# A change to a kernel

A Trainium2 kernel in raw Bass. Each change is traced through the code before it is run; then its result is given, and at the end why.

## The inputs

From the reference program:

~~~python
kernel_name = 'mk_conv_preact_d2_conv_nchw512_r2_0f2770'
~~~

The reference program's inputs, by name, type and shape:

~~~text
x: float32 [2, 256, 32, 32]
L0_conv_norm_w: float32 [256]
L0_conv_norm_b: float32 [256]
L0_conv_in_proj_w: float32 [1024, 256]
L0_conv_conv_w: float32 [512, 1, 4]
L0_conv_conv_b: float32 [512]
L0_conv_x_proj_w: float32 [48, 512]
L0_conv_dt_proj_w: float32 [512, 16]
L0_conv_dt_proj_b: float32 [512]
L0_conv_A_log: float32 [512, 16]
L0_conv_D: float32 [512]
L0_conv_out_proj_w: float32 [256, 512]
L1_conv_qkv_w: float32 [768, 256]
L1_conv_dw_w: float32 [768, 1, 5, 5]
L1_conv_pw_w: float32 [96, 8, 8]
L1_conv_proj_w: float32 [256, 512]
L1_conv_bn_gamma: float32 [256]
L1_conv_bn_beta: float32 [256]
L1_conv_bn_mean: float32 [256]
L1_conv_bn_var: float32 [256]
~~~

## The kernel

This version passes the check below. Parts that the changes do not touch are left out, as marked.

~~~python
import itertools
from contextlib import ExitStack
import concourse.bass as bass
from concourse import mybir
ALU = mybir.AluOpType
ACT = mybir.ActivationFunctionType
F32 = mybir.dt.float32
BF16 = mybir.dt.bfloat16
P = 128
B = 2
C = 256
CT = C // P
HW = 32
L = HW * HW
HALF = 512
DI = 512
# ... lines 17 to 20 left out
KC = 4
# ... lines 22 to 24 left out
QN = 4
# ... lines 26 to 29 left out
HD = 8
PATCH_W = 4
EDGE = 2
AROWS = HW // 2 + EDGE
ACOLS = HW // PATCH_W + 1
# ... lines 35 to 42 left out
PADW = HW + 4
# ... lines 44 to 51 left out
def mamba_attention_kernel(nc, a, out):
    with ExitStack() as ctx:
# ... lines 54 to 57 left out
        X = sb("X", [P, B, CT, L])[:, :, :, :]
        arena = sb("arena", [P, 20480])
        mid = sb("mid", [P, 20608])
        def view(t, at, *shape):
# ... lines 62 to 66 left out
            return t[:, at:at + n].rearrange(pat, **dict(zip(names, shape)))
        XG = X
        SQ = view(arena, 0, B, CT, L)
        RS = view(arena, 8192, B, L)
        XDB = view(arena, 16384, B, HALF)
# ... lines 72 to 74 left out
        XC = view(mid, 0, NG, L)
# ... lines 76 to 87 left out
        PATCH = tuple(view(arena, 8 * AREA * s, 2, PATCH_W, AROWS, ACOLS) for s in range(2))
# ... lines 89 to 91 left out
        TAPW = view(arena, 18560, GROUPS, ROWBLOCKS, 2, PATCH_W)
# ... lines 93 to 101 left out
        QR = (view(mid, 4096, 4, L), view(mid, 16512, 4, L))
# ... lines 103 to 117 left out
        FOLDED = ((win_rest[:, 0:C], win_rest[:, C:]), (view(mid, 0, 4, C)[:, 0], view(mid, 0, 4, C)[:, 1]),
# ... lines 119 to 143 left out
        APROD = sb("APROD", [P, HW, HW])
        PS = ctx.enter_context(nc.psum_tensor("PS", [P, 8, HALF], F32))
        def pair(k):
            return PS[:, 2 * k:2 * k + 2, :].rearrange("p a b -> p (a b)")
        def bank(k, c):
            return PS[:, 2 * k + c, :]
# ... lines 150 to 166 left out
        def tapped(t, q):
            at = taps_at + HD * HD * t + q
            step = list(wpr_flat.ap[0])
            return bass.AP(wpr_flat.tensor, at, [step, [1, PATCH_W], [1, WINDOW]])
# ... lines 171 to 185 left out
        def project_bank(v):
            return bank(0, v % 2)
# ... lines 188 to 223 left out
        names = """ld_dwq pwq_rd tap_rd mx_ps mq_rd ld_x_b0 ld_x_b1 ld_cst ld_cols ld_win ld_xp ld_dtw ld_taps st_taps ld_mix ld_pw ld_tap ld_w1 ld_x1 ld_c0 ld_c1 ld_dt0 ld_dt1 ld_dt2 ld_dt3 ld_sel ld_wo ld_g0 ld_g1 ld_g2 ld_g3 st_d0 st_d1 st_d2 ld_q0 ld_q1 ld_q2 raw_rd inv_rd inv_ps wpr_rd c_st dt_st0 dt_st1 dt_st2 dt_st3 dt_st4 dt_st5 dt_st6 dt_st7 cleared
# ... lines 225 to 231 left out
            tap_mv wt_rd cv_ps cv_rd vk_ps ks_rd ksum_rd vkb_rd vkt_rd gw_ps gw_rd den_ps den_ln den_rd bc_ps o_rd pr_ps pr_rd st_out""".split()
        S = {n: sem(n) for n in names}
# ... lines 234 to 240 left out
        PAIR_USERS = ("z0 x6 V3 z1 xd1 z4 tr5 tr6 y0".split(),
# ... lines 242 to 244 left out
        LEFT_BY_HEAD = (("ln_lnv", 4), ("ln_lnv", 2), ("ld_cst", 16), ("ln_cent", 4))
        def pair_of(what, i):
            return next(k for k, users in enumerate(PAIR_USERS) if f"{what}{i}" in users)
        def freed(what, i):
            k = pair_of(what, i)
            at = PAIR_USERS[k].index(f"{what}{i}")
            if at == 0:
                name, value = LEFT_BY_HEAD[k]
                return S[name], value
            last = PAIR_USERS[k][at - 1]
# ... lines 255 to 269 left out
        def _(sp):
# ... lines 271 to 274 left out
            sp.wait_ge(S["cleared"], 3)
# ... lines 276 to 279 left out
            sp.wait_ge(S["cleared"], 4)
# ... lines 281 to 284 left out
            def spread_weights():
                sp.wait_ge(S["ld_taps"], 16 * QT)
                for t in range(QT):
                    for c in range(2):
                        for y in range(2):
                            sp.dma_start(tap_rows[c, t * P:(t + 1) * P, PATCH_W * y:PATCH_W * y + PATCH_W, :], tapped(t, HD * y + PATCH_W * c)).then_inc(S["st_taps"], 16)
# ... lines 291 to 294 left out
            def load_dt(k, g, n, two):
                b, h = divmod(k, 2)
                tiles = slice(2 * two, 2 * two + 2)
# ... lines 298 to 305 left out
            def store_c(b):
                sp.wait_ge(S["xd_rd"], 2 * b + 2)
                for c in range(2):
                    sp.dma_start(c_rows[b][:, c * HALF:(c + 1) * HALF], XDB[64 * c + R + NS:64 * c + XD, b, :]).then_inc(S["c_st"], 16)
# ... lines 310 to 344 left out
            for q in range(QN * STEPS):
                s, part = divmod(q, QN)
                k = s // DT_
                for half, g, n, two in spread.get(q, ()):
                    sp.wait_ge(S["da_rd"], q)
                    if half == 2 and g == 0:
                        sp.wait_ge(S["u_ps"], STEPS // 2)
                    if half == 3 and g == 1:
                        sp.wait_ge(S["u_ps"], STEPS)
                    if half == 3 and g >= 2:
                        sp.wait_ge(S["y_rd"], 2 * DT_)
                    load_dt(half, g, n, two)
                if part == 0 and s % DT_ == 2 and 0 < k < STEPS // DT_ - 1:
                    sp.wait_ge(S["g_rd"], DT_ * k)
                    load_c(k + 1)
                if q == QN * (STEPS * 3 // 4 + 2):
                    sp.wait_ge(S["da_rd"], QN * STEPS * 3 // 4)
                    sp.dma_start(WOUT[:, :, :], a["wout"].rearrange("(t p) n -> p t n", p=P)).then_inc(S["ld_wo"], 16)
            sp.wait_ge(S["u_ps"], 2 * STEPS)
            sp.dma_start(WPR, a["wpr"].rearrange("(t p) n -> p t n", p=P)).then_inc(S["ld_w1"], 16)
            sp.wait_ge(S["y_ps"], STEPS)
            sp.dma_start(WQ, a["wq"].rearrange("(t p) n -> p t n", p=P)).then_inc(S["ld_w1"], 16)
            for b in range(B):
                sp.dma_start(X[:, b], a["x"][b].rearrange("(t p) l -> p t l", p=P)).then_inc(S["ld_x1"], 16)
            sp.dma_start(DWQ, a["dw"][0:P]).then_inc(S["ld_dwq"], 16)
            sp.dma_start(PWQ, a["pw"][0:P]).then_inc(S["ld_dwq"], 16)
            def load_taps(n):
                t = ORDER[n]
                if n:
                    sp.wait_ge(S["tap_mv"], 2 * n)
                for c in range(2):
                    sp.dma_start(TAPR[64 * c:64 * c + 64], tap_rows[c, t * P:(t + 1) * P].rearrange("(g i) r m -> (i r) g m", i=HD)).then_inc(S["ld_tap"], 16)
            def take_patches(k, half):
                n, b = MADE[k]
                slot, use = slot_of(k)
                sp.wait_ge(st_patch[slot], 16 * use + 16)
                if n >= 2:
                    sp.wait_ge(S["cv_ps"], CHUNKS * (n - 2) + 2 * half + 2)
                for c in range(2):
                    rows = patch_rows[k, c:c + P * 8 * AREA].rearrange("(g r m) -> r g m", g=GROUPS, m=AREA)
                    sp.dma_start(TAKEN[n % 2][64 * c:64 * c + 64, 8 * half:8 * half + 8, b, :], rows[:, 8 * half:8 * half + 8, :]).then_inc(ld_taken[2 * (n % 2) + half], 16)
            def store_q(q):
                n, j = divmod(q, CHUNKS)
                sp.wait_ge(S["cv_rd"], q + 1)
                for pp in range(2):
                    rows = slice(GROUPS * (2 * j + pp), GROUPS * (2 * j + pp) + GROUPS)
                    for b in range(B):
                        at = (2 * pp + b) * P
                        sp.dma_start(QR[b][rows, 2 + ORDER[n], :], TMP[q % 3][:, at:at + P]).then_inc(ld_q[q % 3], 16)
            sp.wait_ge(S["st_taps"], 16 * QT * 4)
            load_taps(0)
            for k in (0, 1, 3):
                take_patches(k, 0)
                take_patches(k, 1)
            load_taps(1)
            take_patches(4, 0)
            take_patches(4, 1)
            for n in range(2, CONVS):
                one, two = MADE.index((n, 0)), MADE.index((n, 1))
                take_patches(one, 0)
                take_patches(two, 0)
                load_taps(n)
                take_patches(one, 1)
                take_patches(two, 1)
            for j in range(CHUNKS):
# ... lines 410 to 416 stand in the diff
        def _(pool):
            pool.memset(EPSC[:, :], EPS).then_inc(S["cleared"], 1)
            pool.memset(EPSA[:, :], EPS_ATT).then_inc(S["cleared"], 1)
            pool.memset(DTW[:, :], 0.0).then_inc(S["cleared"], 1)
            pool.memset(wpr_flat[:, 0:QT * HD * HD], 0.0).then_inc(S["cleared"], 1)
            pool.memset(XDB[:, :, :], 1.0).then_inc(S["cleared"], 1)
            pool.wait_ge(S["ld_cst"], 16)
            pool.wait_ge(S["ld_cols"], 16)
            pool.tensor_tensor(DIAGD, IDENT.unsqueeze(1).broadcast_to([P, DT_, P]),
                               DD.unsqueeze(2).broadcast_to([P, DT_, P]), ALU.mult).then_inc(S["diagd_rd"], 1)
            def times_x(e):
                pool.wait_ge(S["xc_rd"], e + 1)
                pool.wait_ge(S["dt_rd"], e + 1)
                if e >= 2:
                    pool.wait_ge(S["dxt_ps"], e - 1)
                pool.tensor_tensor(DXB[:, e % 2], dt(e), XC[:, e], ALU.mult).then_inc(S["dx_rd"], 1)
            for e in range(NG):
                times_x(e)
            pool.wait_ge(S["dxt_ps"], NG - 1)
            pool.memset(mid[:, 16384 + HALF:16384 + HALF + 1], 0.0).then_inc(S["zero_d"], 1)
            for s in range(STEPS):
                b, h, nq, g = step_of(s)
                k = s // DT_
                pool.wait_ge(S["scan_rd"], 2 * s + 2)
                if h == 0:
                    pool.tensor_copy(CARRY[:, DT_ * b + g, nq, :], HB[s % 4][:, :, HALF - 1]).then_inc(S["kept"], 1)
                    pool.wait_ge(S["kept"], NQ * DT_ * b + DT_ * nq + g + 1)
                pool.wait_ge(ld_crow[k % 2], 16 * QN * (k // 2 + 1))
                pool.tensor_tensor(HB[s % 4], HB[s % 4], CROW[:, k % 2:k % 2 + 1, :].broadcast_to([P, QN, HALF]), ALU.mult).then_inc(S["g_rd"], 1)
            pool.wait_ge(S["u_ps"], 2 * STEPS)
            pool.wait_ge(S["scan_rd"], 2 * STEPS)
            pool.wait_ge(S["y_ps"], STEPS)
            def place_taps(n):
                pool.wait_ge(S["ld_tap"], 32 * (n + 1))
                if n:
                    pool.wait_ge(S["wt_rd"], 2 * ROWBLOCKS * n)
                rows = TAPR[:, :, 0:2 * ROWBLOCKS * HD - PATCH_W].rearrange("p g (k x) -> p g k x", x=PATCH_W)[:, :, ::2, :]
                for y in range(2):
                    pool.tensor_copy(TAPW[:, :, :, 1 - y, ::-1], rows[:, :, y::2, :]).then_inc(S["tap_mv"], 1)
            def mix_taps(h):
                n, half = divmod(h, 2)
                t = ORDER[n]
                shape = [P, 8, HD, HD]
                pool.wait_ge(S["tap_mv"], 2 * n + 2)
                pool.wait_ge(S["ld_pw"], 32)
                if h >= 2:
                    pool.wait_ge(S["cv_ps"], 2 * (h - 1))
                for y in range(ROWBLOCKS):
                    pool.tensor_tensor(WCONV[h % 2][:, :, y], TAPW[:, 8 * half:8 * half + 8, y].rearrange("p g y x -> p g (y x)").unsqueeze(2).broadcast_to(shape),
                                       PWR[:, GROUPS * t + 8 * half:GROUPS * t + 8 * half + 8, :].unsqueeze(3).broadcast_to(shape), ALU.mult).then_inc(S["wt_rd"], 1)
            place_taps(0)
            mix_taps(0)
            mix_taps(1)
            pool.wait_ge(S["op_ps"], UNITS)
            edges = arena[:, 0:2 * 8 * AREA]
            by_pixel = edges.rearrange("p (k a b) -> p k a b", a=AROWS, b=ACOLS)
            for row in (0, AROWS - 1):
                pool.memset(by_pixel[:, :, row, :], 0.0).then_inc(S["pad_zero"], 1)
            by_row = edges.rearrange("p (k x a b) -> p k x a b", x=PATCH_W, a=AROWS, b=ACOLS)
            pool.memset(by_row[:, :, 0:2, 1:AROWS - 1, 0], 0.0).then_inc(S["pad_zero"], 1)
            pool.memset(by_row[:, :, 2:4, 1:AROWS - 1, ACOLS - 1], 0.0).then_inc(S["pad_zero"], 1)
            for part in (PADQ[:, 0:EDGE, :], PADQ[:, PADW - EDGE:, :], PADQ[:, EDGE:PADW - EDGE, 0:EDGE], PADQ[:, EDGE:PADW - EDGE, PADW - EDGE:]):
                pool.memset(part, 0.0).then_inc(S["pad_zero"], 1)
            pool.wait_ge(S["ld_dwq"], 32)
# ... lines 481 to 488 left out
        def _(act):
            act.dma_start(COLS[:, :], a["cols"]).then_inc(S["ld_cols"], 16)
            act.dma_start(cst[:, :, :], a["cst"]).then_inc(S["ld_cst"], 16)
# ... lines 492 to 494 left out
            act.wait_ge(S["cleared"], 2)
            def group_rstd(n):
                ph, b = divmod(n, B)
                cols = slice(CT * b, CT * b + CT)
# ... lines 499 to 502 left out
            def squares(b, c):
                part = slice(c * HALF, (c + 1) * HALF)
                for t in range(CT):
                    act.wait_ge(S["ln_cent"], 4 * b + 2 * c + t + 1)
                    act.activation(SQ[:, b, t, part], XG[:, b, t, part], ACT.Square).then_inc(S["ln_sq"], 1)
# ... lines 508 to 513 left out
            def pixel_affine(b, c):
                for t in range(CT):
                    part = XG[:, b, t, c * HALF:(c + 1) * HALF]
                    act.wait_ge(S["ln_mul"], 4 * b + 2 * c + t + 1)
                    act.activation(part, part, ACT.Identity, bias=NB[:, t:t + 1], scale=NW[:, t:t + 1]).then_inc(S["ln_aff"], 1)
            def out_rstd(u):
                part = slice(2 * u, 2 * u + 2)
                act.wait_ge(S["on_stat"], 2 * u + 2)
                act.activation(RSO[:, part], MVO[:, part, 1], ACT.Ln, bias=EPSC[:, :]).then_inc(S["on_lnv"], 1)
                act.wait_ge(S["on_lnv"], u + 1)
                act.activation(RSO[:, part], RSO[:, part], ACT.Exp, scale=-0.5).then_inc(S["on_rstd"], 1)
# ... lines 525 to 546 left out
            def take_xdbl(b):
                act.wait_ge(S["xd_ps"], b + 1)
                act.wait_ge(S["cleared"], 5)
                for c in range(2):
                    rows = slice(64 * c, 64 * c + XD)
                    act.activation(XDB[rows, b], bank(pair_of("xd", b), 0)[rows, :], ACT.Copy).then_inc(S["xd_rd"], 1)
# ... lines 553 to 636 left out
            def decay(q):
# ... lines 638 to 645 left out
                for i in (2 * p, 2 * p + 1):
                    at, first = (i - 2 * p) * HALF, 0 if h else i % 2
                    act.activation(DECAY[q % 3][:, at + first:at + HALF], DTR[2 * b + h][g][:, i, first:HALF], ACT.Exp,
# ... lines 649 to 678 left out
            def take_qkv(k):
                n, b = MADE[k]
                act.wait_ge(S["qkv_ps"], k + 1)
                src = pair(qkv_pair(k)).rearrange("p (a y b x) -> p y x a b", y=2, b=HW // PATCH_W, x=PATCH_W)
                if n == CONVS:
# ... lines 684 to 687 left out
                    for r in range(0, HW, HD):
                        act.activation(PADQ[:, EDGE + r:EDGE + r + HD, EDGE:EDGE + HW], pair(qkv_pair(k))[:, r * HW:(r + HD) * HW].rearrange("p (y x) -> p y x", x=HW), ACT.Copy).then_inc(S["pad_rd"], 1)
                    inner = PADQ[:, EDGE:EDGE + HW, EDGE:EDGE + HW].rearrange("p (a y) (b x) -> p y x a b", y=2, x=PATCH_W)
                    act.wait_ge(S["pad_rd"], 4 * k + 4)
                    q = QR[b][:, ORDER[n]].rearrange("p (y x a b) -> p y x a b", y=2, x=PATCH_W, b=HW // PATCH_W)
# ... lines 693 to 712 left out
                if is_q(n):
                    q = QR[b][:, ORDER[n]].rearrange("p (y x a b) -> p y x a b", y=2, x=PATCH_W, b=HW // PATCH_W)
# ... lines 715 to 729 left out
            def take_conv(q):
                n, j = divmod(q, CHUNKS)
                e = PIXEL_USES.index(q)
                act.wait_ge(S["tr_ps"], e + 1)
                if n >= 2:
                    act.wait_ge(S["vk_ps"], 4)
                src = bank(2, e % 2).rearrange("p (b c r) -> p b c r", b=B, r=HD)
                cols = slice(32 * j, 32 * j + 32)
                if ORDER[n] < 4:
                    act.activation(KT[:, :, 1, :, cols].rearrange("p b r c -> p b c r"), src, ACT.Relu).then_inc(S["kv_rd"], 1)
                else:
                    act.activation(VT[:, :, 1, :, j, 0:32].rearrange("p b r c -> p b c r"), src, ACT.Copy).then_inc(S["kv_rd"], 1)
            def take_mix(b):
                act.wait_ge(S["mx_ps"], b + 1)
                src = pair(0).rearrange("p (a y b x) -> p y x a b", y=2, b=HW // PATCH_W, x=PATCH_W)
                q = QR[b][:, 2 + ORDER[CONVS]].rearrange("p (y x a b) -> p y x a b", y=2, x=PATCH_W, b=HW // PATCH_W)
                for y in range(2):
                    act.activation(q[:, y], src[:, y], ACT.Relu).then_inc(S["mq_rd"], 1)
            def folded(s):
                b, w = group_of(s)
                act.wait_ge(S["gw_ps"], s + 1)
                if w % 2:
                    act.wait_ge(S["qkv_ps"], B * QT)
                act.activation(FOLDED[w][b], bank(3, s % 2)[:, 0:C], ACT.Copy).then_inc(S["gw_rd"], 1)
            def reciprocal(a):
                act.wait_ge(S["den_ps"], a + 1)
                if a:
                    act.wait_ge(S["bc_ps"], 2 * a)
                act.activation(DEN, den_bank(a), ACT.Ln, bias=EPSA[:, :]).then_inc(S["den_ln"], 1)
                act.wait_ge(S["den_ln"], a + 1)
                act.activation(DEN, DEN, ACT.Exp, scale=-1.0).then_inc(S["den_rd"], 1)
            def act_steps(steps):
                for what, i in steps:
                    if what == "qkv":
                        take_qkv(i)
                    elif what == "raw":
                        take_raw(*i)
                    elif what == "mix":
                        take_mix(i)
                    elif what == "fold":
                        folded(i)
                    elif what == "den":
                        reciprocal(i)
            take_qkv(0)
            take_qkv(1)
            group_rstd(3)
            take_raw(0, 0)
            take_raw(0, 1)
            take_raw(1, 0)
            take_raw(1, 1)
            take_qkv(2)
            take_qkv(3)
            take_raw(3, 0)
            take_raw(3, 1)
            take_qkv(4)
            act.preload_act_table_set(LN_EXP)
            take_raw(4, 0)
            take_raw(4, 1)
            take_qkv(5)
            folded(0)
            take_qkv(6)
            for n in range(CONVS):
                for j in range(CHUNKS):
                    q = CHUNKS * n + j
                    if q - 1 in PIXEL_USES:
                        take_conv(q - 1)
                    act_steps(after(n, j))
# ... lines 797 to 803 stand in the diff
                pe.matmul(bank(GN_PAIR[ph][b], 0)[:, 0:CT], GRP8, MV[:, CT * b:CT * b + CT, 0], start=True, stop=True).then_inc(S["gn_mu_ps"], 1)
            def group_var(n):
                ph, b = divmod(n, B)
                pe.wait_ge(S["gn_v"], n + 1)
                pe.matmul(bank(GN_PAIR[ph][b], 1)[:, 0:CT], GRP8, GV[:, CT * b:CT * b + CT], start=True, stop=True).then_inc(S["gn_var_ps"], 1)
            def pixel_mean(b, c):
                pe.wait_ge(S["in_out"], 6 if b else 2 * c + 2)
                for t in range(CT):
                    mm = pe.matmul(bank(MEAN_PAIR[b], c), ONES, XG[:, b, t, c * HALF:(c + 1) * HALF], start=(t == 0), stop=(t == CT - 1))
                mm.then_inc(S["ln_mu_ps"], 1)
            def pixel_var(b, c):
                pe.wait_ge(S["ln_sq"], 4 * b + 2 * c + 2)
# ... lines 816 to 823 stand in the diff
            group_var(1)
            pe.wait_ge(S["gn_rstd"], 1)
            pixel_var(0, 0)
            pixel_var(0, 1)
            pe.wait_ge(S["gn_rstd"], 2)
            pixel_mean(1, 0)
            pixel_mean(1, 1)
            def project_in(what, e):
                b, m = divmod(e, DT_)
                pe.wait_ge(*freed(what, e))
                at = m * P if what == "x" else DI + m * P
                for c in range(2):
                    pe.wait_ge(S["ln_out"], 4 * b + 2 * c + 2)
                    for t in range(CT):
                        mm = pe.matmul(bank(pair_of(what, e), c), WIN[:, t, at:at + P], XG[:, b, t, c * HALF:(c + 1) * HALF], start=(t == 0), stop=(t == CT - 1))
                mm.then_inc(S["xi_ps" if what == "x" else "zi_ps"], 1)
            def xdbl(b, t):
                if t == 0:
                    pe.wait_ge(*freed("xd", b))
                pe.wait_ge(S["xc_rd"], DT_ * b + t + 1)
                for c in range(2):
                    mm = pe.matmul(bank(pair_of("xd", b), 0)[64 * c:64 * c + XD, :], XPW[:, t, :], XC[:, DT_ * b + t, c * HALF:(c + 1) * HALF],
                                   start=(t == 0), stop=(t == DT_ - 1))
                if t == DT_ - 1:
                    mm.then_inc(S["xd_ps"], 1)
            def b_by_time(b):
                pe.wait_ge(S["xd_rd"], 2 * b + 2)
                for j in range(BLK):
                    c, at = j // 4 * 64, j % 4 * P
                    mm = pe.matmul(bank(pair_of("xd", b), j // 4)[:, j % 4 * NS:(j % 4 + 1) * NS], XDB[c:c + 64, b, at:at + P], IDENT[c:c + 64, c + R:c + R + NS], start=True, stop=True)
                mm.then_inc(S["bt_ps"], 1)
            def dt_preact(e):
                b, g = divmod(e, DT_)
                pe.wait_ge(S["xd_rd"], 2 * b + 2)
                pe.wait_ge(*freed("V", e))
                for c in range(2):
                    rows = slice(64 * c, 64 * c + 64)
                    mm = pe.matmul(bank(pair_of("V", e), c), DTW[rows, g * P:(g + 1) * P], XDB[rows, b, :], start=True, stop=True)
                mm.then_inc(S["v_ps"], 1)
            def dx_by_time(e):
                pe.wait_ge(S["dx_rd"], e + 1)
                pe.wait_ge(*freed("tr", e))
                for j in range(BLK):
                    mm = pe.transpose(bank(pair_of("tr", e), j // 4)[:, (j % 4) * P:(j % 4 + 1) * P], DXB[:, e % 2, j * P:(j + 1) * P], IDENT)
                mm.then_inc(S["dxt_ps"], 1)
            def rates_by_four():
                pe.wait_ge(*freed("rates", 0))
                pe.wait_ge(S["rate_rd"], 1)
                for i in range(QN):
                    for n in range(QN):
                        to = bank(pair_of("rates", 0), 0)[32 * n:32 * n + 32, NS * i:NS * i + NS].rearrange("p (g n) -> p g n", g=DT_)
                        mm = pe.matmul(to, IDENT[:, 32 * i:32 * i + 32], RATES.rearrange("p g (q n) -> p g n q", n=QN)[:, :, n, :], start=True, stop=True)
                mm.then_inc(S["quad_ps"], 1)
            def late_rates_by_four():
                pe.wait_ge(*freed("halves", 0))
                pe.wait_ge(S["rate_rd"], B)
                for i in range(QN):
                    for n in range(QN):
                        to = bank(pair_of("halves", 0), 0)[32 * n:32 * n + 32, NS * i:NS * i + NS].rearrange("p (g n) -> p g n", g=DT_)
                        mm = pe.matmul(to, IDENT[:, 32 * i:32 * i + 32], RATES1.rearrange("p g (q n) -> p g n q", n=QN)[:, :, n, :], start=True, stop=True)
                mm.then_inc(S["quad_ps"], 1)
            pe.wait_ge(S["ld_win"], 16)
            project_in("x", 0)
# ... lines 887 to 946 left out
            def state_sum(s, c):
                b, h, nq, g = step_of(s)
                at = c * HALF // 2
                part = slice(at, at + HALF // 2)
# ... lines 951 to 955 left out
                if nq == 1 + c:
                    for i in range(QN):
                        pe.matmul(PS[32 * i:32 * i + 32, g, part], DIAGD[:, g, 32 * i:32 * i + 32], XC[:, DT_ * b + g, h * HALF + at:h * HALF + at + HALF // 2],
                                  start=False, stop=False)
                for i in range(QN):
                    mm = pe.matmul(PS[32 * i:32 * i + 32, g, part], SUMQ[:, :], HB[s % 4][:, i, part], start=(nq == 0 and c == 0), stop=(nq == NQ - 1 and c == 1))
# ... lines 962 to 979 left out
            def out_proj(u):
                b, i = divmod(u, BLK // 2)
                pe.wait_ge(S["y_rd"], (BLOCKS if b else B) * DT_)
                for k in range(2):
                    at = (2 * i + k) * P
                    for t in range(DT_):
                        mm = pe.matmul(unit_bank(u)[:, k * C:k * C + C], XC[:, DT_ * b + t, at:at + P], WOUT[:, t, :], start=(t == 0), stop=(t == DT_ - 1))
                mm.then_inc(S["op_ps"], 1)
            def out_back(u):
# ... lines 989 to 997 left out
                for k in range(2):
                    for t in range(CT):
                        at = (2 * (i % 2) + k) * P
                        mm = pe.transpose(back_bank(c, t)[:, at:at + P], XOP[:, u, k, t * P:(t + 1) * P], IDENT)
# ... lines 1002 to 1027 left out
            def raw_by_pixel(k, half):
# ... lines 1029 to 1034 left out
                for j in range(4):
                    at = (4 * half + j) * P
                    mm = pe.transpose(bank(2, e % 2)[:, j * P:(j + 1) * P], RAW[i % 2][:, at:at + P], IDENT)
# ... lines 1038 to 1046 left out
            def conv(q):
# ... lines 1048 to 1057 left out
                for pp in range(2):
                    for y in range(ROWBLOCKS):
                        for g in range(2):
                            at = 4 * j + 2 * pp + g
                            rows = TAKEN[n % 2][:, at, :, :].rearrange("p b (a x) -> p b a x", x=ACOLS)[:, :, y:y + HW // 2, 0:HW // PATCH_W]
                            w = WCONV[half][:, at % 8, y].rearrange("p o r -> p (o r)")
                            mm = pe.matmul(bank(1, q % 2)[64 * g:64 * g + 64, 256 * pp:256 * pp + 256], w, rows, start=(y == 0), stop=(y == ROWBLOCKS - 1))
                mm.then_inc(S["cv_ps"], 1)
            def states(s):
                b, k = s % 2, s // 2 % 2
                n = s // 4 * 2 + 1
                if k == 0:
                    pe.wait_ge(S["kv_rd"], PIXEL_USES.index((MADE.index((n, b)), 1)) + 1)
                else:
                    pe.wait_ge(S["kv_rd"], PIXEL_USES.index(CHUNKS * n + CHUNKS - 1) + 1)
                if s == 0:
                    pe.wait_ge(S["gn_ln"], 2 * B)
                elif s == 1:
                    pe.wait_ge(S["wpr_rd"], 1)
                if s >= 2:
                    pe.wait_ge(S["gw_rd"], s - 1)
                for j in range(BLK):
                    for c in range(QN):
                        mm = pe.matmul(bank(3, s % 2)[32 * c:32 * c + 32, 0:33], KT[:, b, k, j, 32 * c:32 * c + 32], VT[:, b, k, j, c, :], start=(j == 0), stop=(j == BLK - 1))
                mm.then_inc(S["vk_ps"], 1)
            def fold(s):
                b, w = group_of(s)
                pe.wait_ge(S["vkt_rd"], s + 1)
                pe.wait_ge(S["ks_rd"], s + 1)
                pe.wait_ge(S["wpr_rd"], 1)
                pe.matmul(bank(3, s % 2)[:, 0:C], VKT[s % 2], WPR[:, w, :], start=True, stop=True).then_inc(S["gw_ps"], 1)
            def denominators(a):
                w = a // 2 + a % 2 * 2
                pe.wait_ge(S["ksum_rd"], 2 * a + 2)
                if a == 0:
                    pe.wait_ge(S["pad_rd"], 4 * B * QT)
                else:
                    pe.wait_ge(S["o_rd"], 4 * a)
                if a == 3:
                    pe.wait_ge(S["cv_rd"], CHUNKS * CONVS)
                if w < 2:
                    pe.wait_ge(S["q_rd"], 8 * w + 8)
                elif w == 2:
                    pe.wait_ge(S["mq_rd"], 2 * B)
                else:
                    for slot in range(3):
                        pe.wait_ge(ld_q[slot], stored(slot, CHUNKS * CONVS))
                for b in range(B):
                    for c in range(2):
                        at = 64 * b + 32 * c
                        mm = pe.matmul(den_bank(a)[at:at + 32, :], KSUM[:, (2 * a + b) % 6], QR[b][:, w, c * HALF:(c + 1) * HALF], start=True, stop=True)
                mm.then_inc(S["den_ps"], 1)
            def mix(b):
                pe.wait_ge(S["tap_rd"], TAPN * (b + 1))
                pe.wait_ge(S["pwq_rd"], 1)
                if b:
                    pe.wait_ge(S["mq_rd"], 2)
                else:
                    pe.wait_ge(S["o_rd"], 4)
                for c in range(2):
                    mm = pe.matmul(bank(0, c), GRP8, QR[b][:, 2, c * HALF:(c + 1) * HALF], start=True, stop=True)
                mm.then_inc(S["mx_ps"], 1)
            def spread(i):
                a, b = divmod(i, B)
                pe.wait_ge(S["den_rd"], a + 1)
                if a == 3:
                    pe.wait_ge(S["gw_rd"], 8)
                    if b:
                        pe.wait_ge(S["kv_rd"], len(PIXEL_USES))
                elif b:
                    pe.wait_ge(S["o_rd"], 4 * a + 2)
                for c in range(2):
                    at = 64 * b + 32 * c
                    mm = pe.matmul(spread_bank(a, b, c), SPREAD[at:at + 32, :], DEN[at:at + 32, :], start=True, stop=True)
# ... lines 1132 to 1147 stand in the diff
                pe.wait_ge(S["gn_out"], CT * (b + 1))
                if k < 2:
                    pe.wait_ge(S["op_rd"], UNITS // 2 + 2 * k + 2)
                if k >= 2:
                    pe.wait_ge(S["pad_rd"], 4 * pair_before(k) + 4)
                    pe.wait_ge(S["raw_rd"], sum(i <= pair_before(k) for i in RAWS))
                for c in range(2):
                    for u in range(CT):
                        mm = pe.matmul(bank(qkv_pair(k), c), WQ[:, u, t * P:(t + 1) * P], XG2[:, b, u, c * HALF:(c + 1) * HALF], start=(u == 0), stop=(u == CT - 1))
                mm.then_inc(S["qkv_ps"], 1)
            def pe_steps(steps):
                for what, i in steps:
                    if what == "qkv":
                        qkv(i)
                    elif what == "raw":
                        raw_by_pixel(*i)
                    elif what == "states":
                        states(i)
                    elif what == "mix":
                        mix(i)
                    elif what == "fold":
                        fold(i)
                    elif what == "den":
                        denominators(i)
                    elif what == "spread":
                        spread(i)
                    elif what == "project":
                        project(i)
            qkv(0)
            out_back(7)
            qkv(1)
            group_mean(3)
            pe.wait_ge(S["x1_rd"], 2 * B * CT)
            raw_by_pixel(0, 0)
            raw_by_pixel(0, 1)
            group_var(3)
            qkv(2)
            raw_by_pixel(1, 0)
            raw_by_pixel(1, 1)
            qkv(3)
            states(0)
            pe.wait_ge(S["inv_rd"], CT)
            for m in range(CT):
                mm = pe.matmul(bank(3, 1)[:, m * P:(m + 1) * P], INVB[:, m], IDENT, start=True, stop=True)
            mm.then_inc(S["inv_ps"], 1)
            qkv(4)
            raw_by_pixel(3, 0)
            raw_by_pixel(3, 1)
            qkv(5)
            raw_by_pixel(4, 0)
            raw_by_pixel(4, 1)
            fold(0)
            qkv(6)
            states(1)
            for n in range(CONVS):
                for j in range(CHUNKS):
                    q = CHUNKS * n + j
                    conv(q)
                    if q - 1 in PIXEL_USES:
                        conv_by_pixel(q - 1)
                    pe_steps(after(n, j))
            pe_steps(LAST)
        @block.vector
        def _(dve):
# ... lines 1212 to 1216 left out
            def group_deviation(n):
                ph, b = divmod(n, B)
                cols = slice(CT * b, CT * b + CT)
# ... lines 1220 to 1226 left out
                dve.tensor_tensor(GV[:, cols], GV[:, cols], MV[:, cols, 1], ALU.add).then_inc(S["gn_v"], 1)
            def apply_first(c):
                dve.wait_ge(S["gn_rstd"], 1)
                for t in range(CT):
                    part = X[:, 0, t, c * HALF:(c + 1) * HALF]
                    dve.tensor_scalar(part, part, GM[:, t:t + 1], GR[:, t:t + 1], ALU.subtract, ALU.mult).then_inc(S["in_pre"], 1)
                for t in range(CT):
                    part = XG[:, 0, t, c * HALF:(c + 1) * HALF]
                    dve.wait_ge(S["in_pre"], 2 * c + t + 1)
                    dve.tensor_scalar(part, part, CLAMP, -CLAMP, ALU.min, ALU.max).then_inc(S["in_out"], 1)
# ... lines 1237 to 1242 left out
            def pixel_center(b, c):
                dve.wait_ge(S["ln_mu_ps"], 2 * b + c + 1)
                for t in range(CT):
                    part = XG[:, b, t, c * HALF:(c + 1) * HALF]
                    dve.tensor_tensor(part, part, bank(MEAN_PAIR[b], c), ALU.subtract).then_inc(S["ln_cent"], 1)
# ... lines 1248 to 1255 left out
            def pixel_scale(b, c):
                dve.wait_ge(S["ln_rstd"], 2 * b + c + 1)
                dve.wait_ge(S["ln_cent"], 4 * b + 2 * c + 2)
                for t in range(CT):
                    part = XG[:, b, t, c * HALF:(c + 1) * HALF]
                    dve.tensor_tensor(part, part, RS[:, b, c * HALF:(c + 1) * HALF], ALU.mult).then_inc(S["ln_mul"], 1)
            def pixel_clamp(b, c):
                for t in range(CT):
                    part = XG[:, b, t, c * HALF:(c + 1) * HALF]
                    dve.wait_ge(S["ln_aff"], 4 * b + 2 * c + t + 1)
                    dve.tensor_scalar(part, part, CLAMP, -CLAMP, ALU.min, ALU.max).then_inc(S["ln_out"], 1)
# ... lines 1267 to 1269 left out
            dve.wait_ge(S["ld_cst"], 16)
# ... lines 1271 to 1289 left out
            def convolve(e):
# ... lines 1291 to 1293 left out
                for k in range(KC - 1):
                    if k:
                        dve.wait_ge(S["c1_self"], (KC - 2) * e + k)
                    part = XC[:, e, KC - 1 - k:]
                    dve.scalar_tensor_tensor(out=part, in0=x[:, 0:L - KC + 1 + k], scalar=CW[:, m, k:k + 1], in1=part,
                                             op0=ALU.mult, op1=ALU.add).then_inc(S["c1_rd" if k == KC - 2 else "c1_self"], 1)
# ... lines 1300 to 1329 left out
            def scan(s, p):
# ... lines 1331 to 1344 left out
                if h:
                    dve.wait_ge(S["kept"], NQ * DT_ * b + DT_ * nq + g + 1)
                    first, second = (CARRY[:, DT_ * b + g, nq, 2 * p + r:2 * p + r + 1] for r in range(2))
                    dve.tensor_tensor_scan(HB[s % 4][:, 2 * p, :], DECAY[q % 3][:, 0:HALF], bank(2 + p, 0), first, ALU.mult, ALU.add)
                    dve.tensor_tensor_scan(HB[s % 4][:, 2 * p + 1, :], DECAY[q % 3][:, HALF:], bank(2 + p, 1), second, ALU.mult, ALU.add).then_inc(S["scan_rd"], 1)
                else:
                    if b and p + 2 * nq * DT_ + 2 * g < 3:
                        dve.wait_ge(S["zero_again"], p + 2 * g + 1)
                    dve.tensor_tensor_scan(HB[s % 4][:, 2 * p:2 * p + 2, :].rearrange("p g l -> p (g l)"), DECAY[q % 3], pair(2 + p), 0.0, ALU.mult, ALU.add).then_inc(S["scan_rd"], 1)
# ... lines 1354 to 1356 left out
            def gate(s):
# ... lines 1358 to 1360 left out
                part = slice(h * HALF, (h + 1) * HALF)
                dve.tensor_tensor(XC[:, DT_ * b + g, part], PS[:, g, :], SZ[:, DT_ * b + g, part], ALU.mult).then_inc(S["y_rd"], 1)
# ... lines 1363 to 1391 left out
            def out_add(b, c):
                part = slice(c * HALF, (c + 1) * HALF)
                dve.wait_ge(S["bk_ps"], 4 * b + 2 * c + 2)
                dve.wait_ge(S["ld_x1"], 32)
                for t in range(CT):
                    dve.tensor_tensor(X[:, b, t, part], back_bank(c, t), X[:, b, t, part], ALU.add).then_inc(S["x1_rd"], 1)
# ... lines 1398 to 1412 left out
            out_norm(0)
            clamp_output(2)
            out_norm(1)
            out_stats(2)
            clamp_output(3)
            out_stats(3)
            out_norm(2)
            out_add(0, 0)
            out_norm(3)
            out_sums(0, 0)
            clamp_output(4)
            out_stats(4)
            out_add(0, 1)
            out_sums(0, 1)
            out_norm(4)
            clamp_output(5)
            out_stats(5)
            group_deviation(2)
            out_norm(5)
            clamp_output(6)
            out_stats(6)
            group_apply(2)
            out_add(1, 0)
            out_norm(6)
            out_sums(1, 0)
            clamp_output(7)
            out_stats(7)
            dve.memset(VT.rearrange("p b k r q c -> p (b k r q) c")[:, :, 32:33], 1.0).then_inc(S["one_set"], 1)
            out_norm(7)
            out_add(1, 1)
            out_sums(1, 1)
            group_deviation(3)
            group_apply(3)
            dve.wait_ge(S["bn_ln"], 2)
            dve.tensor_tensor(INV[:, :], INV[:, :], BNG, ALU.mult).then_inc(S["bn_self"], 1)
            dve.wait_ge(S["bn_self"], 1)
            dve.tensor_tensor(SHF[:, :], BNM, INV[:, :], ALU.mult).then_inc(S["bn_self"], 1)
            dve.wait_ge(S["bn_self"], 2)
            dve.tensor_tensor(SHF[:, :], BNB, SHF[:, :], ALU.subtract).then_inc(S["bn_rd"], 1)
            dve.wait_ge(S["bn_rd"], 1)
            def take_states(s):
                dve.wait_ge(S["vk_ps"], s + 1)
                w = s % 4
                dve.tensor_copy(KS[:, w:w + 1], bank(3, s % 2)[:, 32:33]).then_inc(S["ks_rd"], 1)
                if s >= 2:
                    dve.wait_ge(S["vkt_rd"], s - 1)
                dve.transpose(VKB[s % 2], bank(3, s % 2)[:, 0:32]).then_inc(S["vkb_rd"], 1)
                dve.wait_ge(S["vkb_rd"], s + 1)
                if s >= 2:
                    dve.wait_ge(S["gw_ps"], s - 1)
                dve.tensor_tensor(VKT[s % 2].rearrange("p (q c) -> p q c", q=QN), VKB[s % 2].unsqueeze(1).broadcast_to([P, QN, 32]),
                                  MASK.rearrange("p (q c) -> p q c", q=QN), ALU.mult).then_inc(S["vkt_rd"], 1)
                dve.wait_ge(S["ks_rd"], s + 1)
                if s >= 6:
                    dve.wait_ge(S["den_ps"], 1)
                dve.tensor_scalar(KSUM[:, s % 6], HEADS, KS[:, w:w + 1], None, ALU.mult).then_inc(S["ksum_rd"], 1)
            def divide(i):
                a, b = divmod(i, B)
                w = a // 2 + a % 2 * 2
                dve.wait_ge(S["bc_ps"], i + 1)
                for c in range(2):
                    part = QR[b][:, w, c * HALF:(c + 1) * HALF]
                    dve.tensor_tensor(part, part, spread_bank(a, b, c), ALU.mult).then_inc(S["o_rd"], 1)
# ... lines 1476 to 1485 stand in the diff
                if q >= 3 and is_q((q - 3) // CHUNKS):
                    dve.wait_ge(ld_q[q % 3], stored(q % 3, q - 2))
                elif q >= 3:
                    dve.wait_ge(S["tr_ps"], PIXEL_USES.index(q - 3) + 1)
                if is_q(n):
                    dve.tensor_scalar(TMP[q % 3], bank(1, q % 2), 0.0, None, ALU.max).then_inc(S["cv_rd"], 1)
                else:
                    dve.tensor_copy(TMP[q % 3], bank(1, q % 2)).then_inc(S["cv_rd"], 1)
            def tap(t):
                b, i = divmod(t, TAPN)
                acc = QR[b][:, 2].rearrange("p (y x) -> p y x", x=HW)
                near = PADQ[:, i // 5:i // 5 + HW, i % 5:i % 5 + HW]
                if i == 0:
                    dve.wait_ge(S["pad_rd"], 4 * MADE.index((CONVS, b)) + 4)
                    dve.wait_ge(S["ld_dwq"], 32)
                    dve.tensor_scalar(acc, near, DWQ[:, 0:1], None, ALU.mult).then_inc(S["tap_rd"], 1)
                else:
                    dve.wait_ge(S["tap_rd"], t)
                    dve.scalar_tensor_tensor(out=acc, in0=near, scalar=DWQ[:, i:i + 1], in1=acc, op0=ALU.mult, op1=ALU.add).then_inc(S["tap_rd"], 1)
            done = itertools.count()
            def dve_steps(steps):
                for what, i in steps:
                    if what == "taps":
                        for _ in range(i):
                            tap(next(done))
                    if what == "states":
                        take_states(i)
                    elif what == "spread":
                        divide(i)
                    elif what == "project":
                        add_projected(i)
            for m in range(CT):
                dve.tensor_scalar(INVB[:, m], ONES, INV[:, m:m + 1], float(C), ALU.mult, ALU.mult).then_inc(S["inv_rd"], 1)
            for b in range(B):
                for t in range(CT):
                    dve.tensor_scalar(X[:, b, t], X[:, b, t], SHF[:, t:t + 1], None, ALU.add).then_inc(S["bn_rd"], 1)
            for _ in range(4):
                tap(next(done))
            take_states(0)
            dve.wait_ge(S["inv_ps"], 1)
            dve.tensor_tensor(WPR, WPR, bank(3, 1)[:, 0:C].unsqueeze(1).broadcast_to([P, 4, C]), ALU.mult).then_inc(S["wpr_rd"], 1)
            for _ in range(6):
                tap(next(done))
            take_states(1)
            for _ in range(4):
                tap(next(done))
            dve.wait_ge(S["bn_rd"], 1 + B * CT)
            for n in range(CONVS):
                for j in range(CHUNKS):
                    take_chunk(CHUNKS * n + j)
                    dve_steps(after(n, j))
            dve_steps(LAST)
def constants():
    import numpy as np
    p = np.arange(P)
    same_head = (p[:, None] // HD == p[None, :] // HD).astype(np.float32)
    cst = np.zeros((P, 5, P), np.float32)
    cst[:, 0] = same_head / HD
    cst[:, 1] = 1.0 / C
    cst[:, 2] = np.eye(P, dtype=np.float32)
    cst[:, 3] = same_head
    cst[:, 4] = (p[:, None] % 32 == p[None, :] // HD).astype(np.float32)
    sumq = (p[:, None] % 32 == np.arange(32)[None, :]).astype(np.float32)
    heads = (p[:, None] // HD == np.arange(32)[None, :]).astype(np.float32)
    return cst, np.concatenate([sumq, heads], axis=1), np.zeros((1, 16), np.float32)
def kernel(**inputs):
# ... lines 1552 to 1582 left out
    return r.results[0]["out_0"].reshape(B, C, HW, HW)
~~~

## The check

Each version is built for the chip and then run in the instruction-level simulator with its race detector on. The run must end, and the outputs must be finite and agree with the reference within bounds. A version can fail by a data race, a semaphore race, a deadlock, NaN or inf, wrong values, a read of memory that it has not written, or a refusal by the build. The simulator fills memory that was never written with NaN and refuses most reads of bytes that still belong to an earlier tile. The race detector takes semaphore waits and drains, with what follows from them, as order. Queue order serves between TensorE's matmuls and transposes, except in the row-tile case below; on another engine it does not order a compute instruction's write after an earlier compute instruction's read, whatever the distance. It also counts as data races, when nothing orders them, two engines on one PSUM bank and 32-partition quadrant, reads included; two matmuls from different row tiles of one tiling mode into one bank and quadrant; and two Pool instructions in which different Q7 cores both read or both write the same 16 partitions, the cores being counted from each operand's start partition. A wait on an engine's compute instruction covers its earlier compute instructions. Most reads of SBUF or PSUM bytes last written under another tensor's name are refused, padding included.

## Change 1, to the kernel above

~~~diff
--- before.py
+++ after.py
@@ -410,7 +410,7 @@
                 store_q(4 * CHUNKS + j)
             for b in range(B):
                 for m in range(CT):
-                    sp.wait_ge(S["pr_rd"], 8 + 4 * b + 2 + m + 1)
+                    sp.wait_ge(S["pr_rd"], 8 + 4 * b + 2 + m + 1 + b * m)
                     sp.dma_start(out[b, m * P:(m + 1) * P, :], X[:, b, m]).then_inc(S["st_out"], 16)
             sp.wait_ge(S["st_out"], 16 * B * CT)
         @block.gpsimd
@@ -797,7 +797,6 @@
             act_steps(LAST)
         @block.tensor
         def _(pe):
-            pe.wait_ge(S["ld_cst"], 16)
             def group_mean(n):
                 ph, b = divmod(n, B)
                 pe.wait_ge(S["gn_stat"], CT * (n + 1))
@@ -816,8 +815,15 @@
                 for t in range(CT):
                     mm = pe.matmul(bank(VAR_PAIR[b], c), ONES, SQ[:, b, t, c * HALF:(c + 1) * HALF], start=(t == 0), stop=(t == CT - 1))
                 mm.then_inc(S["ln_var_ps"], 1)
+            def products_of_ones(n):
+                for _ in range(n):
+                    pe.matmul(bank(2, 0), XDB[:, 0, 0:P], XDB[:, 0, :], start=True, stop=True)
+            pe.wait_ge(S["cleared"], 5)
+            products_of_ones(4)
+            pe.wait_ge(S["ld_cst"], 16)
             group_mean(0)
             group_var(0)
+            products_of_ones(2)
             pixel_mean(0, 0)
             group_mean(1)
             pixel_mean(0, 1)
@@ -1132,16 +1138,20 @@
                 mm.then_inc(S["bc_ps"], 1)
             def project(v):
                 p, b, c, m = projected(v)
+                pieces = 2 if v == 15 else 1
                 if v == 0:
                     pe.wait_ge(S["o_rd"], 12)
                 elif v >= 2:
                     pe.wait_ge(S["pr_rd"], v - 1)
-                for k in range(2):
-                    w = p + 2 * k
-                    pe.wait_ge(S["o_rd"], 8 * p + 4 * k + 2 * b + c + 1)
-                    pe.wait_ge(S["gw_rd"], 4 * p + 2 * k + 2)
-                    mm = pe.matmul(project_bank(v), FOLDED[w][b][:, m * P:(m + 1) * P], QR[b][:, w, c * HALF:(c + 1) * HALF], start=(k == 0), stop=(k == 1))
-                mm.then_inc(S["pr_ps"], 1)
+                size = HALF // pieces
+                for piece in range(pieces):
+                    for k in range(2):
+                        w = p + 2 * k
+                        at = c * HALF + piece * size
+                        pe.wait_ge(S["o_rd"], 8 * p + 4 * k + 2 * b + c + 1)
+                        pe.wait_ge(S["gw_rd"], 4 * p + 2 * k + 2)
+                        mm = pe.matmul(project_bank(v)[:, piece * size:piece * size + size], FOLDED[w][b][:, m * P:(m + 1) * P], QR[b][:, w, at:at + size], start=(k == 0), stop=(k == 1))
+                    mm.then_inc(S["pr_ps"], 1)
             def qkv(k):
                 n, b = MADE[k]
                 t = ORDER[n]
@@ -1476,10 +1486,14 @@
             def add_projected(v):
                 p, b, c, m = projected(v)
                 part = X[:, b, m].rearrange("p (a y b x) -> p y x a b", y=2, b=HW // PATCH_W, x=PATCH_W)[:, c]
-                dve.wait_ge(S["pr_ps"], v + 1)
+                from_bank = project_bank(v).rearrange("p (x a b) -> p x a b", x=PATCH_W, b=HW // PATCH_W)
                 if p:
                     dve.wait_ge(S["pr_rd"], v - 7)
-                dve.tensor_tensor(part, project_bank(v).rearrange("p (x a b) -> p x a b", x=PATCH_W, b=HW // PATCH_W), part, ALU.add).then_inc(S["pr_rd"], 1)
+                pieces = 2 if v == 15 else 1
+                for piece in range(pieces):
+                    xs = slice(piece * PATCH_W // pieces, (piece + 1) * PATCH_W // pieces)
+                    dve.wait_ge(S["pr_ps"], v + 1 + piece)
+                    dve.tensor_tensor(part[:, xs], from_bank[:, xs], part[:, xs], ALU.add).then_inc(S["pr_rd"], 1)
             def take_chunk(q):
                 n = q // CHUNKS
                 dve.wait_ge(S["cv_ps"], q + 1)
~~~

### Trace

1. The hunks, in order.
- SP: the wait on `pr_rd` before each output store gains `+ b * m`; only (b=1, m=1) changes. It touches X[:, 1, 1] and `out`.
- PE: the opening `pe.wait_ge(S["ld_cst"], 16)` is removed.
- PE: new `products_of_ones(n)`, matmuls from XDB into `bank(2, 0)`; a wait on `cleared` ≥ 5, four matmuls, the `ld_cst` wait, and two more matmuls after `group_var(0)`.
- PE `project(v)`: v=15 is cut into two pieces of 256 columns in `project_bank(15)`, each incrementing `pr_ps`.
- DVE `add_projected(v)`: v=15 is cut into two adds, each waiting on `pr_ps` ≥ v+1+piece and incrementing `pr_rd`.

2. The moved `ld_cst` wait. Between its old place and its new place stand only function definitions, the `cleared` wait and four matmuls that read XDB alone. `group_mean(0)`, the first reader of GRP8, still follows the wait. No constant is read early.

3. The source of the new matmuls. XDB is `view(arena, 16384, B, HALF)`, shape [128, 2, 512]. It is written by `pool.memset(XDB[:, :, :], 1.0).then_inc(S["cleared"], 1)`, the fifth increment of `cleared`. All five printed increments come from Pool in order, so ≥ 5 is met only when this memset has completed. The stationary operand `XDB[:, 0, 0:P]` is [128, 128], the moving operand `XDB[:, 0, :]` is [128, 512], and the output is one bank of 512 fp32. The shapes are legal and the bytes are written under the name `arena`. Each result is 128.0, finite.

4. Is XDB overwritten while these matmuls read it? The next printed writer is `take_xdbl(b)`, behind `act.wait_ge(S["xd_ps"], b + 1)`. `xd_ps` is incremented by a later PE matmul, and a wait on an engine's compute instruction covers its earlier compute instructions. SQ spans arena 0 to 4096 and RS 8192 to 10240, both below 16384. The overwrite is ordered after the reads.

5. The target `bank(2, 0)` is PS bank 4. The first four matmuls precede every other PE write, and no other engine has PSUM data to read yet. The two after `group_var(0)` would overwrite only the group mean, already read by DVE, if `GN_PAIR[0][0]` were 2. The definitions of `GN_PAIR`, `MEAN_PAIR` and `VAR_PAIR` are left out. The printed `LEFT_BY_HEAD` gives pair 2 the entry `("ld_cst", 16)`, while pairs 0, 1 and 3 wait on `ln_lnv` and `ln_cent`. So pair 2 carries no pending reader out of the head phase, which is consistent with the head not using it. Later users of pair 2 are PE matmuls in queue order with their own `start=True`, and their readers wait on those matmuls. No fault shows in the printed lines.

6. The counts for v < 15. With pieces = 1, size = 512 and `at = c * HALF`; the matmuls and waits equal the old ones. `xs = slice(0, 4)` is the whole x axis. The wait `pr_ps` ≥ v+1 is unchanged and now stands after the `pr_rd` wait, which alters nothing. For v=0: bank(0,0), `pr_ps` goes to 1. For v=7: bank(0,1), `pr_ps` goes to 8. For v=14: bank(0,0), `pr_ps` goes to 15 and `pr_rd` to 15.

7. The SP counts. `projected(v)` is left out, but the passing waits fix it: 8+4b+2+m+1 gives 11, 12, 15, 16, which matches v = 8p+4b+2c+m with c=1. So v=15 is p=1, b=1, c=1, m=1. `pr_rd` now ends at 17: 15 after v=14, 16 after piece 0, 17 after piece 1. The new wait for (1,1) is 8+4+2+1+1+1 = 17, reached and covering both pieces. The other three waits stay at 11, 12, 15. The store of X[:, 1, 1] is ordered after its last write, and no wait exceeds the total.

8. The values of the split. `from_bank` is "p (x a b) -> p x a b" with x=4, b=8, so a=16 and each x covers 128 columns. Piece 0 has xs = 0:2, columns 0 to 255; piece 1 has xs = 2:4, columns 256 to 511. PE writes piece 0 to columns 0:256 from `QR[1][:, w, 512:768]` and piece 1 to columns 256:512 from 768:1024. The mapping agrees with the unsplit form.

9. The accumulation flags. The PE order is: piece 0 k=0 (start), piece 0 k=1 (stop), piece 1 k=0 (start), piece 1 k=1 (stop). The Trainium skill, "PSUM — Partial Sum Buffer", states that a starting matmul clears the written-bits of the whole bank on its quadrants but leaves the data. Piece 0's group is finished before piece 1 starts, and nothing accumulates onto columns 0:256 afterwards. The sums stay right.

10. The bank at v=15. `project_bank(15)` is `bank(0, 1)`, PS bank 1, all 128 partitions, for both pieces. Is DVE's read of piece 0 ordered with PE's write of piece 1?
- PE waits `pr_rd` ≥ 14, which frees the bank from v=13's read.
- PE runs piece 0; `pr_ps` becomes 16.
- DVE's piece 0 waits `pr_ps` ≥ 15+1+0 = 16 and reads `from_bank[:, 0:2]`, bank 1 columns 0:256.
- PE goes on to piece 1. Its waits are `o_rd` ≥ 8+4k+2+1+1 = 12, then 16, and `gw_rd` ≥ 6, then 8. These are the same values piece 0 has already passed; they say nothing of `add_projected(15)`.
- The `pr_rd` wait stands outside the piece loop at 14, while DVE's piece 0 read brings `pr_rd` to 16.

So PE's piece 1 writes are not after DVE's piece 0 read. Nor is that read after those writes, since it waits for 16 and piece 1 signals 17. The columns are disjoint, but the same page of the Trainium skill states that a TensorE write and a VectorE read on one bank and quadrant collide even at different addresses. The check counts two engines on one bank and quadrant as a data race. All four quadrants of bank 1 are shared here, with no order in either direction.

11. The remaining places. DVE's two adds write `part[:, 0:2]` and `part[:, 2:4]`, disjoint elements of X, both after `pr_rd` ≥ 8. `pr_ps` has one incrementing engine and `pr_rd` has one, so each waited value names one instruction. DVE's piece 1 waits for 17, which PE reaches without waiting on DVE past 14; no cycle arises.

12. Weighing. The warm-up matmuls close on `cleared` ≥ 5 and on `xd_ps`, with the pair assignments of the head unprinted but consistent with a free bank 4. Counts, values and flags of the split are right. The fault from step 10 follows from printed lines and holds on every schedule, because no semaphore chain joins the two accesses. The forecast is a data race in PSUM bank 1 between DVE's read of piece 0 and PE's matmuls of piece 1 at v=15.

Verdict before the run: it fails with a data race (chance of passing: 5 in 100).

### Result

The version failed with a data race.

~~~text
PsumBankConflict: PSUM bank conflict (core 0): DVE READ(PS) and the earlier PE WRITE(PS) both use PSUM bank 1, partitions 0-31, and nothing orders them: the earlier instruction is PE instruction #5822 and engine DVE is only synchronized with PE instructions through #5820.
Prior Instruction I-8879 :  PE Matmult wait:S[gw_rd]>=8 out=[dt.float32@PS_set+768:[[4096, 128], [1, 256]]] in=[dt.float32@mid_set+20352:[[20608, 128], [1, 256]], dt.float32@mid_set+896:[[20608, 128], [1, 128]]] start_tensor_calc=False stop_tensor_calc=True tile_size=(128, 128) tile_position=(0, 0)  update:S[pr_ps]++1
Current Instruction I-10190 : DVE TensorTensor wait:S[pr_ps]>=16 out=[dt.float32@X_set+3104:[[4096, 128], [1, 2], [64, 16], [4, 8]]] in=[dt.float32@PS_set+512:[[4096, 128], [1, 256]], dt.float32@X_set+3104:[[4096, 128], [1, 2], [64, 16], [4, 8]]] op=AluOpType.add  update:S[pr_rd]++1
~~~

## Trying a fix

Step 10 found this: `project_bank(15)` is PS bank 1 for both pieces. PE #5822, the stopping matmul of piece 1 at PS+768, is unordered with DVE's `pr_ps` ≥ 16 read at PS+512. Piece 1 needs another bank, with that bank's last reader awaited.

~~~diff
--- before.py
+++ after.py
@@ -1146,4 +1146,6 @@
                 size = HALF // pieces
                 for piece in range(pieces):
+                    if piece:
+                        pe.wait_ge(S["pr_rd"], v)
                     for k in range(2):
                         w = p + 2 * k
@@ -1151,5 +1153,5 @@
                         pe.wait_ge(S["o_rd"], 8 * p + 4 * k + 2 * b + c + 1)
                         pe.wait_ge(S["gw_rd"], 4 * p + 2 * k + 2)
-                        mm = pe.matmul(project_bank(v)[:, piece * size:piece * size + size], FOLDED[w][b][:, m * P:(m + 1) * P], QR[b][:, w, at:at + size], start=(k == 0), stop=(k == 1))
+                        mm = pe.matmul(project_bank(v - piece)[:, piece * size:piece * size + size], FOLDED[w][b][:, m * P:(m + 1) * P], QR[b][:, w, at:at + size], start=(k == 0), stop=(k == 1))
                     mm.then_inc(S["pr_ps"], 1)
             def qkv(k):
@@ -1487,9 +1489,9 @@
                 p, b, c, m = projected(v)
                 part = X[:, b, m].rearrange("p (a y b x) -> p y x a b", y=2, b=HW // PATCH_W, x=PATCH_W)[:, c]
-                from_bank = project_bank(v).rearrange("p (x a b) -> p x a b", x=PATCH_W, b=HW // PATCH_W)
                 if p:
                     dve.wait_ge(S["pr_rd"], v - 7)
                 pieces = 2 if v == 15 else 1
                 for piece in range(pieces):
+                    from_bank = project_bank(v - piece).rearrange("p (x a b) -> p x a b", x=PATCH_W, b=HW // PATCH_W)
                     xs = slice(piece * PATCH_W // pieces, (piece + 1) * PATCH_W // pieces)
                     dve.wait_ge(S["pr_ps"], v + 1 + piece)
~~~

Piece 1 moves to `bank(0, 0)`, whose v=14 read has ended once `pr_rd` reaches 15. DVE reads piece 0 from `bank(0, 1)` meanwhile, and reads piece 1 only after `pr_ps` reaches 17. The add of v=14 needs only `pr_ps` 15, so the new wait closes no cycle. Totals and columns are unchanged. `project(14)` already waited for `o_rd` 16, so no divide still reads either bank. The remaining risk lies in left-out lines. Chance of passing: 93 in 100.

The patched version passed the check.

The run confirms that the race is gone and that no check finds another; the patched version was not run on a chip. It cures the fault: the two accesses now use different banks. Another bank was not strictly needed: a wait in PE for `pr_rd` ≥ 16 before piece 1, or one in DVE for `pr_ps` ≥ 17 before piece 0's add, would also order the accesses, but would give up their overlap. Piece 1 gives up overlap with the add of v=14, since it now waits for `pr_rd` ≥ 15, but may still overlap piece 0's add. The forecast's `o_rd` 16 for `project(14)` rests on step 7's reading of the left-out `projected(v)`. `products_of_ones` was not tested alone.

## Why change 1 failed

The rule that decides is that of the check and of the Trainium skill, "PSUM — Partial Sum Buffer": two engines may not use one bank and quadrant unordered, even at disjoint columns. In the unsplit kernel the single `pr_ps` increment followed the last write of each v, and the next write to that bank waited for the read.

A chip would be harmed too (not run): that page reports a collision error, status 1004, and mostly wrong read data when the accesses overlap in time, which is likely here, since piece 1 follows piece 0 at once.

The trace in hindsight. Step 10 decided it. Step 7 inferred the left-out `projected(v)`. The message confirms p=1, b=1, c=1, m=1: `X_set+3104` = 2048+1024+32, and `mid_set+20352` = 16512+3·1024+768.

Step 5 rested on the left-out `GN_PAIR`, `MEAN_PAIR` and `VAR_PAIR`, inferred from `LEFT_BY_HEAD`. The patched version keeps `products_of_ones`, the split and the store wait of 17, so in the simulator bank 4 was free and steps 7 and 8 hold. Step 9, on two groups in one bank, agrees with the PSUM page, but the patched version does not test it, since its two pieces lie in different banks. The trace named no second fault, and the run showed none.

To carry over. When a matmul output is split into pieces so that a reader can start on the first piece early, check the PSUM bank and quadrant of each piece. Accesses by two engines to disjoint columns of one bank and quadrant can still collide unless the read is ordered after the last write there or the next write is ordered after the read.
